# A change to a kernel

A Trainium2 kernel in raw Bass. Each change is traced through the code before it is run; then its result is given, and at the end why.

## The inputs

The reference program's inputs, by name, type and shape:

~~~text
x: float32 [4, 512, 256]
ctx_1024: float32 [4, 512, 256]
mask_1x1xSxS2_bf1: bool [1, 1, 512, 512]
mask_BxSxS2_ik1: int32 [4, 512, 512]
mask_BxS2_bf0: bool [4, 512]
L0_attn_w_q: float32 [16, 16, 16]
L0_attn_w_k: float32 [16, 16, 16]
L0_attn_w_v: float32 [16, 16, 16]
L0_xattn_Wv: float32 [16, 16]
L0_xattn_Wk: float32 [16, 16]
L0_xattn_Wq: float32 [16, 16]
L0_xattn_Wo: float32 [256, 256]
L0_xattn_bo: float32 [256]
L0_ffn_sim_matrix: float32 [256, 16]
L0_ffn_gates: float32 [16]
L0_ffn_q_proj: float32 [16, 256, 64]
L0_ffn_k_proj: float32 [16, 256, 64]
L0_ffn_v_proj: float32 [16, 256, 64]
L0_ffn_o_proj: float32 [16, 64, 256]
L1_attn_Wq: float32 [256, 256]
L1_attn_Wkv: float32 [512, 256]
L1_attn_Wo: float32 [256, 256]
L1_xattn_Wq: float32 [256, 256]
L1_xattn_bq: float32 [256]
L1_xattn_Wk: float32 [256, 256]
L1_xattn_bk: float32 [256]
L1_xattn_Wv: float32 [256, 256]
L1_xattn_bv: float32 [256]
L1_xattn_Wo: float32 [256, 256]
L1_xattn_bo: float32 [256]
L1_ffn_W_fc: float32 [1024, 256]
L1_ffn_ln_w: float32 [1024]
L1_ffn_ln_b: float32 [1024]
L1_ffn_W_proj: float32 [256, 1024]
L2_attn_Wqkv: float32 [256, 768]
L2_attn_bqkv: float32 [768]
L2_attn_gamma_q: float32 [256]
L2_attn_beta_q: float32 [256]
L2_attn_gamma_k: float32 [256]
L2_attn_beta_k: float32 [256]
L2_attn_Wo: float32 [256, 256]
L2_attn_bo: float32 [256]
L2_xattn_Wq: float32 [1024, 256]
L2_xattn_bq: float32 [1024]
L2_xattn_Wk: float32 [1024, 256]
L2_xattn_bk: float32 [1024]
L2_xattn_Wv: float32 [1024, 256]
L2_xattn_bv: float32 [1024]
L2_xattn_Wo: float32 [256, 1024]
L2_xattn_bo: float32 [256]
L2_ffn_rms_w: float32 [256]
L2_ffn_gate_w: float32 [8, 256]
L2_ffn_W1: float32 [8, 256, 1024]
L2_ffn_b1: float32 [8, 1024]
L2_ffn_W2: float32 [8, 1024, 256]
L2_ffn_b2: float32 [8, 256]
L3_attn_Wqkv: float32 [256, 768]
L3_attn_Wout: float32 [256, 256]
L3_attn_bout: float32 [256]
L3_xattn_W: float32 [256, 256]
L3_xattn_b: float32 [256]
L3_xattn_D: float32 [1, 256]
L3_ffn_hasher_w: float32 [32, 256]
L3_ffn_keys: float32 [64, 32]
L3_ffn_values_down: float32 [64, 256, 32]
L3_ffn_values_up: float32 [64, 32, 256]
L3_ffn_scale: float32 [1]
~~~

## The kernel

This version passes the check below. Parts that the changes do not touch are left out, as marked.

~~~python
from contextlib import ExitStack, contextmanager
import concourse.bass as bass
import numpy as np
from concourse import mybir
F32 = mybir.dt.float32
BF16 = mybir.dt.bfloat16
F32R = mybir.dt.float32r
I32 = mybir.dt.int32
U32 = mybir.dt.uint32
U8 = mybir.dt.uint8
ALU = mybir.AluOpType
ACT = mybir.ActivationFunctionType
AX = mybir.AxisListType
B, T, D, P = 4, 512, 256, 128
NT, NC = T // P, D // P
H, HD, PITCH = 16, D // 16, 32
GROUPS = H * PITCH // P
PAIRS = H // 2
STACK = 4 * HD
SPARE = 3 * HD
ROUND = 8
DK = 64
F = 1024
EXPERTS, HIDDEN_CHUNKS = 8, F // P
MIX, MIXD = 16, 64
SLOTS, SLOTD = 64, 32
BANK = 512
BANKS = 8
WARM_LAYERNORM, WARM_RECIPROCAL, WARM_ROUTER, WARM_TAIL = 12, 8, 12, 2
# ... lines 30 to 36 stand in the diff
    "L0_ffn": [("sim", 32), ("gates", 16), ("q", 2048), ("k", 2048), ("v", 2048), ("o", 2048)],
    "L1_attn": [("wq", 512), ("wk", 512), ("wv", 512), ("wo", 1024)],
    "L1_xattn": [("wq", 512), ("wk", 512), ("wv", 512), ("wo", 512), ("bq", 2), ("bk", 2),
                 ("bv", 256), ("bo", 256)],
    "L1_ffn": [("fc", 2048), ("proj", 2048), ("ln_w", 8), ("ln_b", 8), ("bo", 256)],
# ... lines 42 to 51 left out
CONSTS = [("ident", P), ("causal", BANK), ("gather", PITCH), ("scatter", GROUPS * P), ("guard8", 1), ("guard6", 1), ("ones_k", 1), ("iota", 64), ("ones", P), ("upto", P), ("blocks", P),
          ("expert_rows", 1), ("half", 16), ("minus_half", 16)]
SUBLAYERS = list(WIDTHS)
EXPERT = 2 * D * F // P
TILES = B * T // P + EXPERTS - 1
HALF_TILES = (TILES + 1) // 2
def offsets(fields):
    at, out = 0, {}
    for name, width in fields:
        out[name] = (at, width)
        at += width
    return out, at
def pack_width(name):
    return sum(width for _, width in WIDTHS[name])
ARENAS = [max(*(pack_width(n) for n in SUBLAYERS[0::2]), pack_width("L2_ffn") + 2 * EXPERT),
          max(pack_width(n) for n in SUBLAYERS[1::2])]
class Net:
    def __init__(self, nc, ctx):
        self.nc, self.ctx = nc, ctx
        self.banks = [[ctx.enter_context(nc.semaphore(f"sem_{half}_{i}")) for i in range(SEMS)] for half in range(2)]
        self.turn = 0
        self.tensors = 0
        self.psum = ctx.enter_context(nc.psum_tensor("psum", [P, BANKS, BANK], F32))
# ... lines 75 to 77 left out
        for _ in range(products):
            pe.matmul(self.psum[:, bank, :], self.select[:, 0, :], self.select[:, 0:BANK // P, :], start=True, stop=True)
    def sbuf(self, name, shape, dt=F32, ctx=None):
        self.tensors += 1
        return (ctx or self.ctx).enter_context(self.nc.sbuf_tensor(f"{name}_{self.tensors}", shape, dt))
# ... lines 83 to 93 left out
    def __init__(self, engine, rows, cols, mms, out, finish, split=None):
        self.engine, self.rows, self.cols, self.mms = engine, rows, cols, mms
# ... lines 96 to 102 left out
def finished(eng, p, ps):
    src = ps[0:p.rows, 0:p.cols]
    if p.split:
        src = src.rearrange("p (a b) -> p a b", a=p.split)
    kind, *args = p.finish
    if kind == "act":
        func, bias, scale = args
        kw = {} if bias is None else {"bias": bias}
        return eng.activation(p.out, src, func, scale=scale, **kw)
# ... lines 112 to 116 left out
    if kind == "twice":
        table, other_out, other_table = args
# ... lines 119 to 127 left out
def products(net, table, start=None):
# ... lines 129 to 168 left out
def cols_out(engine, w, width, src, m, out, finish=COPY, rows=P, n=T, bias=None):
# ... lines 170 to 172 left out
def rows_out(engine, src, t, w, width, at, n, out, finish=COPY, bias=None, split=None):
    terms = [(src[:, k, t * P:(t + 1) * P], w[:, k * width + at:k * width + at + n]) for k in range(src.shape[1])]
    if bias is not None:
        row = bias[:, at:at + n]
# ... lines 177 to 180 left out
        self.net, self.x, self.xn, self.xc, self.need, self.parts, self.whole, self.room = net, x, xn, xc, need, parts, whole, room
def open_norm(norm, sem, banks):
    norm.banks = banks
    norm.stats_done, norm.mv_done, norm.guarded = sem("stats"), sem("mean and variance"), sem("variance + eps")
    norm.rstd_done, norm.xn_done, norm.turned_done = sem("1/std of a tile"), sem("normalised tile"), sem("tile turned")
    norm.high_done = sem("turned tile copied, with its high part")
# ... lines 187 to 202 left out
    net = norm.net
# ... lines 204 to 206 left out
def low_part(norm, dve, t):
    dve.wait_ge(norm.high_done, t + 1)
# ... lines 209 to 235 left out
        mm = pe.transpose(norm.net.psum[:, norm.banks[t], c * P:(c + 1) * P], norm.xn[:, t, c * P:(c + 1) * P], norm.net.ident)
# ... lines 237 to 239 left out
        norm.net.keep_warm(pe, WARM_TAIL, bank=norm.banks[NT - 1])
        turn_tile(norm, pe, t)
def copy_turned(norm, act):
    for t in range(NT):
# ... lines 244 to 248 left out
        ins.then_inc(norm.high_done, 1)
class Start:
    def __init__(self, x, fetches=(), bias=None):
        self.x, self.fetches, self.bias = x, fetches, bias
def fetch(start, sp):
    for signal, to, source in start.fetches:
        sp.dma_start(to, source).then_inc(signal, 16)
# ... lines 256 to 260 left out
def layernorm(net, x, xn, xc, bias=None, fetches=()):
    with ExitStack() as ctx:
# ... lines 263 to 265 left out
        with net.block() as (block, sem):
            stats_done, mv_done, rstd_done = sem("stats"), sem("mean and variance"), sem("1/std")
            xn_done, turned_done, guarded = sem("normalised tile"), sem("transposed chunk"), sem("variance + eps")
            bias_done = sem("bias added to a tile")
# ... lines 270 to 274 left out
            def _(pool):
# ... lines 276 to 279 left out
                if bias is not None:
                    for t in range(NT):
# ... lines 282 to 284 left out
                        pool.tensor_tensor(x[:, t, :], x[:, t, :], bias, ALU.add).then_inc(bias_done, 1)
            @block.sync
            def _(sp):
                for signal, to, source in fetches:
                    sp.dma_start(to, source).then_inc(signal, 16)
# ... lines 290 to 315 left out
def wide_attention(net, q, k, values, width, causal, finish, keep=None, gone=None, norm=None):
    masked = causal or keep is not None
    score_banks = (0, 1, 6, 7)
    with ExitStack() as ctx:
# ... lines 320 to 327 left out
        with net.block() as (block, sem):
            scores_done, kept_done, max_done, probs_done = sem("scores"), sem("kept"), sem("maximum"), sem("exp")
            turned_done, copied_done, out_done = sem("transposed"), sem("transpose copied"), sem("p @ v")
# ... lines 331 to 372 left out
            def _(dve):
                def maximum(t):
                    dve.wait_ge(scores_done, t + 1)
                    src = net.psum[:, score_banks[t], 0:span[t]]
                    if not masked:
                        dve.tensor_reduce(nmax[:, t:t + 1], src, AX.X, ALU.max, negate=True).then_inc(max_done, 1)
                        return
                    if keep is not None:
                        if t >= 2:
                            dve.wait_ge(max_done, t - 1)
                        dve.tensor_tensor(kept[:, t % 2, :], src, keep, ALU.mult).then_inc(kept_done, 1)
                        dve.wait_ge(kept_done, t + 1)
                        src, mask = kept[:, t % 2, :], gone
                    else:
                        mask = net.causal[:, BANK - span[t]:BANK]
                    dve.tensor_tensor_reduce(scores[:, t, 0:span[t]], src, mask, -1.0, 3e38, ALU.add, ALU.min,
# ... lines 389 to 398 left out
                for t in range(NT):
# ... lines 400 to 406 left out
                    if norm is not None:
                        behind_tile(norm, dve, t, tile_done)
            @block.scalar
            def _(act):
                for t in range(NT):
                    act.wait_ge(max_done, t + 1)
                    src = scores[:, t, 0:span[t]] if masked else net.psum[:, score_banks[t], 0:span[t]]
                    act.activation(probs[:, t, 0:span[t]], src, ACT.Exp, bias=nmax[:, t:t + 1],
                                   scale=-1.0 if masked else 1.0, accum_out=total[:, t:t + 1]).then_inc(probs_done, 1)
                if norm is not None:
                    copy_turned(norm, act)
def softmax_heads(net, W, x, qsrc, ksrc, scale, causal, guard, norm, start, jobs=None, rope=None):
# ... lines 419 to 426 stand in the diff
    table = [jobs(j, c) for c in range(NC) for j in range(2)]
    def slot(p, n):
        return tiles * p + n + (p - 1 + (n >= PUT_AT) if p else 0)
    def put_slot(p):
        return tiles * (p + 1) + p + (PUT_AT if p + 1 < PAIRS else 0)
    def bank_of(s):
        return ring[s % len(ring)]
    def job_bank(n, which):
        return 3 + 2 * (n % 2) + which if rope else 3 + n
    turns = put_slot(PAIRS - 1) + 1
    with ExitStack() as ctx:
        sb = lambda name, shape, dt=F32: net.sbuf(name, shape, dt, ctx=ctx)
        qs, ks = sb("qs", [P, PAIRS, T], F32R), sb("ks", [P, PAIRS, T], F32R)
        v, o = sb("v", [P, NT, H, PITCH]), sb("o", [P, GROUPS, T])
        high, low = sb("high", [P, 4, T], F32R) if norm.room is None else norm.room, sb("low", [P, 4, T], F32R)
        nmax, spread = sb("nmax", [P, PAIRS, NT, 2]), sb("spread", [P, 2, NT, P])
# ... lines 443 to 445 left out
        rotated = o
        def probs(n):
            p, kt = divmod(n, steps)
            return second_probs[:, kt % 2, :, :] if p % 2 else first_probs[:, kt, :, :]
# ... lines 450 to 456 stand in the diff
            split_high, split_done, turned_done = sem("high part of -max"), sem("low part of -max"), sem("-max transposed")
            colscores_done, probs_done = sem("transposed scores"), sem("exp")
            pv_done, o_done = sem("p @ v of four heads over a key tile"), sem("output copied")
            totals_done, inverse_done = sem("sums of a group on rows"), sem("1/sum of a group")
            widened = sem("1/sum of a group, for each partition of a head")
            spread_done, scaled, out_done = sem("1/sum on the heads' partitions"), sem("group scaled"), sem("output of a tile")
            bias_done, added = sem("bias added to x"), sem("output of a tile added to x")
# ... lines 464 to 469 stand in the diff
            def _(pool):
                pool.memset(spread[:, :, :, :], 0.0).then_inc(cleared, 1)
                if rope:
                    for n in range(len(table)):
                        pool.wait_ge(cos_done, n + 1)
                        pool.wait_ge(sin_done, n + 1)
                        pool.tensor_tensor(value[:, n, :], value[:, n, :], rotated[:, n, :], ALU.add).then_inc(value_done, 1)
                pool.memset(v[:, :, :, HD + 1:], 0.0).then_inc(zeroed, 1)
                pool.memset(v[:, :, :, HD:HD + 1], 1.0).then_inc(zeroed, 1)
                add_bias(start, pool, bias_done)
# ... lines 480 to 498 stand in the diff
                    for c in range(NC):
                        mm = pe.matmul(net.psum[:, 7, 0:D], ksrc[:, c, t * P:(t + 1) * P], W["wv"][:, c * D:(c + 1) * D],
                                       start=c == 0, stop=c == NC - 1)
# ... lines 502 to 514 stand in the diff
                            for j, half in enumerate(halves):
                                mm = pe.matmul(net.psum[:, bank_of(s + j), qt * P:w], net.half_ident[half, i, :],
                                               net.half_causal[half, i, :], start=False, stop=i == 1)
                    mm.then_inc(scores_done, 1)
                def put(p):
# ... lines 520 to 522 left out
                    for t in range(NT):
                        mm = pe.transpose(net.psum[:, bank_of(s), t * P:(t + 1) * P], spread[:, p % 2, t, :], net.ident)
                    mm.then_inc(turned_done, 1)
                def col_scores(n):
                    p, kt = divmod(n, steps)
                    if kt == 0:
# ... lines 529 to 539 stand in the diff
                            for j, half in enumerate(halves):
                                mm = pe.matmul(net.psum[:, 3 + 2 * (n % 2) + j, lo:lo + P], net.half_ident[half, i, :],
                                               net.half_causal_cols[half, i, :], start=False, stop=i == 1)
                    mm.then_inc(colscores_done, 1)
                def weigh(g, kt):
                    pe.wait_ge(probs_done, (2 * g + 1) * steps + kt + 1)
                    if kt == 0:
# ... lines 547 to 551 left out
                    lo = kt * P if causal else 0
                    for u in range(4):
                        mm = pe.matmul(net.psum[u * PITCH:(u + 1) * PITCH, 7, lo:T], v[:, kt, 4 * g + u, :],
                                       probs((2 * g + u // 2) * steps + kt)[:, u % 2, lo:T],
                                       start=kt == 0, stop=kt == steps - 1, tile_position=(0, u * PITCH))
# ... lines 557 to 578 left out
                            mm.then_inc(out_done, 1)
                for n, groups in enumerate(table):
                    if rope and n >= 2:
                        pe.wait_ge(sin_done, n - 1)
                    for which, group in enumerate(groups):
# ... lines 584 to 602 stand in the diff
                            last_p, last_kt = divmod(n - 1, steps)
                            if n and last_p % 2:
                                weigh(last_p // 2, last_kt)
                        if 1 <= p <= PAIRS and i == (PUT_AT // 2 - 1 if p < PAIRS else 0):
                            put(p - 1)
                        if p >= PAIRS:
                            at = (p - PAIRS) * steps + i
                            if at in (1, 3, 5):
                                totals(at // 2)
                            if at in (2, 4, 6):
                                spread_inverse(at // 2 - 1)
                            if at in (3, 5, 7):
                                project(at // 2 - 1)
                weigh(GROUPS - 1, steps - 1)
# ... lines 617 to 620 left out
            def source(n):
                return value[:, n, :] if rope else net.psum[:, job_bank(n, 0), :]
            @block.vector
            def _(dve):
                def maximum(p, n):
                    qt, s = n // 2, slot(p, n)
                    w = (qt + 1) * P if causal else T
                    if n % 2 == 0:
                        dve.wait_ge(scores_done, NT * p + qt + 1)
                    dve.tensor_reduce(nmax[:, p, qt, n % 2:n % 2 + 1], net.psum[:, bank_of(s), 0:w], AX.X, ALU.max,
                                      negate=True).then_inc(row_read, 1)
                def split(p):
                    dve.wait_ge(row_read, slot(p, tiles - 1) + 1)
                    m = nmax[:, p, :, :]
                    if p >= 2:
                        dve.wait_ge(turned_done, p - 1)
                    both = spread[:, p % 2, :, :].rearrange("p t (j c) -> p t j c", j=2)
                    dve.tensor_copy(both[:, :, :, SPARE].bitcast(F32R), m).then_inc(split_high, 1)
                    dve.wait_ge(split_high, p + 1)
                    dve.tensor_tensor(both[:, :, :, SPARE + 1], m, both[:, :, :, SPARE], ALU.subtract).then_inc(split_done, 1)
                def put(p):
                    dve.wait_ge(turned_done, p + 1)
                    dve.tensor_tensor(qs[:, p, :], qs[:, p, :].bitcast(F32), net.psum[:, bank_of(put_slot(p)), :],
                                      ALU.add).then_inc(row_read, 1)
                if rope:
                    for n in range(len(table)):
                        dve.wait_ge(product_done, n + 1)
                        dve.tensor_tensor(value[:, n, :], net.psum[:, job_bank(n, 0), :], rope[0], ALU.mult).then_inc(cos_done, 1)
                        dve.tensor_tensor(rotated[:, n, :], net.psum[:, job_bank(n, 1), :], rope[1], ALU.mult).then_inc(sin_done, 1)
                for n in range(len(table)):
                    dve.wait_ge(high_done, n + 1)
                    dve.tensor_tensor(low[:, n, :], source(n), high[:, n, :].bitcast(F32), ALU.subtract).then_inc(low_done, 1)
                dve.wait_ge(cleared, 1)
                for p in range(PAIRS):
# ... lines 655 to 659 left out
                put(PAIRS - 1)
                for g in range(GROUPS):
                    dve.wait_ge(totals_done, g + 1)
                    dve.reciprocal(inverse[:, g % 2, :, :], net.psum[:, 0, :].rearrange("p (t h d) -> p t h d", t=NT, d=PITCH)[:, :, :, HD]).then_inc(inverse_done, 1)
                    dve.wait_ge(inverse_done, g + 1)
                    dve.tensor_copy(wide_inverse[:, :, :, :].rearrange("p t h d -> p (t h) d"),
                                    inverse[:, g % 2, :, :].rearrange("p t h -> p (t h)").unsqueeze(2).broadcast_to([P, NT * 4, PITCH]))\
# ... lines 667 to 669 left out
                if start.bias is not None:
                    dve.wait_ge(bias_done, 1)
                for t in range(NT):
                    dve.wait_ge(out_done, t // 2 * 2 + 2)
                    dve.tensor_tensor(x[:, t, :], x[:, t, :], net.psum[:, 1 + t // 2, t % 2 * D:(t % 2 + 1) * D], ALU.add).then_inc(added, 1)
# ... lines 675 to 686 stand in the diff
                def copy_out(g):
                    act.wait_ge(pv_done, steps * (g + 1))
                    bias = {} if guard is None else {"bias": guard}
                    act.activation(o[:, g, :], net.psum[:, 7, :], ACT.Identity, **bias).then_inc(o_done, 1)
# ... lines 691 to 706 stand in the diff
                    act.wait_ge(colscores_done, n + 1)
                    if p % 2 and kt >= 2:
                        act.wait_ge(pv_done, p // 2 * steps + kt - 1)
                    if p >= 2:
                        act.wait_ge(pv_done, (p // 2 - 1) * steps + (kt + 1 if p % 2 == 0 else steps))
                    first = 3 + 2 * (n % 2)
                    act.activation(probs(n)[:, :, lo:T], net.psum[:, first:first + 2, lo:T], ACT.Exp, scale=scale).then_inc(probs_done, 1)
                    if n % (2 * steps) == 1 and n > 1:
                        copy_out(n // (2 * steps) - 1)
                copy_out(GROUPS - 1)
                copy_turned(norm, act)
def divide_and_add(net, x, o, w, norm):
    with ExitStack() as ctx:
        inv = net.sbuf("inv", [P, T], ctx=ctx)
        scaled = net.sbuf("scaled", [P, GROUPS, T], ctx=ctx)
        with net.block() as (block, sem):
            sums_done, inverse_done, spread_done = sem("sums gathered"), sem("1/sum"), sem("1/sum on the heads' partitions")
            scaled_done, out_done, added = sem("heads scaled"), sem("output product"), sem("output of a tile added to x")
# ... lines 725 to 769 left out
def add_output(net, x, terms, norm):
    with net.block() as (block, sem):
        out_done, added = sem("output of a tile"), sem("output of a tile added to x")
# ... lines 773 to 797 left out
def copied(engine):
# ... lines 799 to 801 left out
def L0_attn(net, W, x, xn, xc, norm, start, **_):
    with ExitStack() as ctx:
# ... lines 804 to 807 left out
        table = []
        for i, (dst, w) in enumerate(((q, W["wq"]), (k, W["wk"]))):
            for c in range(NC):
                at = 4 * i + 2 * c
# ... lines 812 to 833 left out
def L0_ffn(net, W, x, xn, xc, parts, norm, start, **_):
    jobs = [(t, j) for j in range(3) for t in range(NT)]
    half = MIXD // 2
    span = [(t + 1) * P for t in range(NT)]
    values_from = 2 * NT
    with ExitStack() as ctx:
        sb = lambda name, shape, dt=F32: net.sbuf(name, shape, dt, ctx=ctx)
        gate, qkv = sb("gate", [P, NT, MIX]), sb("qkv", [P, NT, 3, MIXD])
        wh, wl = (sb(f"qkv_{part}", [P, 3, 2 * MIX * MIXD], F32R) for part in ("high", "low"))
# ... lines 843 to 855 left out
        with net.block() as (block, sem):
            step, colsum_done, sim_done, raw_done, exped, sig_done = (sem("step"), sem("column sums"), sem("similarity"),
                                                                      sem("products"), sem("exp"), sem("sigmoid"))
            floor_done, root_done = sem("sums of squares kept above zero"), sem("1/norms")
            high_done, low_done, values_low = sem("high part of a matrix"), sem("low part of q's or k's matrix"), sem("low part of v's matrix")
            product_done, weighed_done, summed_done = sem("products"), sem("weighed"), sem("summed")
            rows_turned, rows_copied = sem("q or k transposed"), sem("q or k copied")
            scores_done, max_done, probs_done = sem("scores"), sem("maximum"), sem("exp of a tile")
            turned_done, copied_done, out_done = sem("exp transposed"), sem("transpose copied"), sem("p @ v")
            mixed_done, mix_turned, mix_copied = sem("mixed"), sem("half a mixed tile transposed"), sem("half a mixed tile copied")
            product_out, added = sem("output of a tile"), sem("output of a tile added to x")
# ... lines 867 to 876 left out
            def _(pool):
# ... lines 878 to 880 left out
                pool.wait_ge(high_done, 3)
# ... lines 882 to 885 left out
            def _(act):
                for j in range(2):
                    act.activation(wh[:, j, :], W["qkv"[j]], ACT.Copy).then_inc(high_done, 1)
                act.activation(sig[:, :], W["gates"], ACT.Sigmoid).then_inc(sig_done, 1)
                act.activation(wh[:, 2, :], W["v"], ACT.Copy).then_inc(high_done, 1)
# ... lines 891 to 907 left out
            def _(pe):
                def job(n):
# ... lines 910 to 913 left out
                    if t == 0 and j < 2:
                        pe.wait_ge(low_done, j + 1)
                    if t == 0 and j == 2:
                        pe.wait_ge(values_low, 1)
                    for h in range(2):
                        for c in range(NC):
                            at = c * MIX * MIXD + h * BANK
# ... lines 921 to 1010 left out
            def _(dve):
# ... lines 1012 to 1017 left out
                def split(j):
                    dve.wait_ge(high_done, j + 1)
                    dve.tensor_tensor(wl[:, j, :], W["qkv"[j]], wh[:, j, :].bitcast(F32), ALU.subtract).then_inc(low_done, 1)
                def weigh(n):
                    t, j = jobs[n]
                    for h in range(2):
                        dve.wait_ge(product_done, 2 * n + h + 1)
                        dve.tensor_tensor(weighed[:, n % 2, h * half:(h + 1) * half, :],
                                          net.psum[:, 2 * slot(n) + h, :].rearrange("p (d e) -> p d e", e=MIX),
                                          gate[:, t, :].unsqueeze(1).broadcast_to([P, half, MIX]), ALU.mult).then_inc(weighed_done, 1)
# ... lines 1028 to 1114 left out
def L1_xattn(net, W, x, xn, xc, cc, norm, start, **_):
    with ExitStack() as ctx:
# ... lines 1117 to 1120 left out
        table = []
# ... lines 1122 to 1130 left out
        src = o[:, :, :, :].rearrange("p c f r -> p c (f r)")
        add_output(net, x, [[(src[:, c, t * P:(t + 1) * P], W["wo"][:, c * D:(c + 1) * D]) for c in range(NC)] for t in range(NT)], norm)
def ternary(net, W):
    with ExitStack() as ctx:
        part = net.sbuf("part", [P, 2], ctx=ctx)
        gamma = net.sbuf("gamma", [P, 2], ctx=ctx)
        edge = net.sbuf("edge", [P, 2, 2], ctx=ctx)
        low = net.sbuf("low", [P, F * D // P], ctx=ctx)
# ... lines 1139 to 1172 left out
def L1_ffn(net, W, x, xn, parts, norm, start, **_):
    chunks, early = F // P, 4
    with ExitStack() as ctx:
# ... lines 1176 to 1178 left out
        high, low = sb("hidden_high", [P, chunks, T], F32R), sb("hidden_low", [P, chunks, T], F32R)
        stats, mv, rstd = sb("stats", [P, NT, 2, 6]), sb("mean_var", [P, NT, 2]), sb("rstd", [P, NT])
        with net.block() as (block, sem):
# ... lines 1182 to 1184 left out
            turned_done, high_done, low_done = sem("a chunk transposed"), sem("high part of a chunk"), sem("low part of a chunk")
# ... lines 1186 to 1284 left out
def L2_attn(net, W, x, xn, xc, norm, start, **_):
    with ExitStack() as ctx:
# ... lines 1287 to 1293 left out
        with net.block() as (block, sem):
            rows_done, values_done = sem("q and k of a tile"), sem("values of a tile")
            copied, stats_done, measured, variance_done = sem("bias added"), sem("stats"), sem("mean and variance"), sem("variance scaled")
# ... lines 1297 to 1456 left out
def heads_of_64(net, q, k, v, oc, turned, diagonal, mrows):
# ... lines 1458 to 1460 left out
    halves = [slice(j * DK, (j + 1) * DK) for j in range(2)]
    terms = ((q[0], k[0]), (q[1], k[0]), (q[0], k[1]))
    with ExitStack() as ctx:
# ... lines 1464 to 1467 left out
        with net.block() as (block, sem):
# ... lines 1469 to 1571 left out
            def _(act):
                def exp(u, j):
                    p, qt = divmod(u, NT)
# ... lines 1575 to 1580 left out
                def copy_second(u):
                    p, qt = divmod(u, NT)
# ... lines 1583 to 1599 left out
def L2_xattn(net, W, x, xn, xc, cc, raw_mask, mask_loaded, room, spot, norm, start, **_):
    with ExitStack() as ctx:
        sb = lambda name, shape, dt=F32: net.sbuf(name, shape, dt, ctx=ctx)
        mrows = sb("mrows", [P, NT, T], BF16)
        q, k = ([sb(f"{name}_{part}", [P, PAIRS, T], F32R) for part in ("high", "low")] for name in "qk")
# ... lines 1605 to 1608 left out
        with net.block() as (block, sem):
            product_done, high_done, low_done = sem("product"), sem("high part"), sem("low part, or values: bank read")
# ... lines 1611 to 1619 left out
            def _(pe):
                for n, (p, is_k) in enumerate(jobs):
                    if n >= BANKS:
                        pe.wait_ge(low_done, n - BANKS + 1)
                    w, src = (W["wk"], cc) if is_k else (W["wq"], xc)
# ... lines 1625 to 1628 left out
                for n, (t, h) in enumerate(value_jobs):
                    pe.wait_ge(low_done, len(jobs) + n - BANKS + 1)
                    for c in range(NC):
                        at = c * F + h * BANK
# ... lines 1633 to 1636 left out
            def _(act):
                for n, (p, is_k) in enumerate(jobs):
                    act.wait_ge(product_done, n + 1)
                    act.activation((k if is_k else q)[0][:, p, :], net.psum[:, n % BANKS, :], ACT.Identity,
                                   bias=(W["bk"] if is_k else W["bq"])[:, p:p + 1]).then_inc(high_done, 1)
            @block.vector
            def _(dve):
                for n, (p, is_k) in enumerate(jobs):
# ... lines 1645 to 1647 left out
                    high, low = k if is_k else q
# ... lines 1649 to 1722 left out
def place_tokens(net, pos, weight, tiles_of, one_hot, rms, gates_d, xr_d, xs_d):
    cols = B * NT
    with ExitStack() as ctx:
        sb = lambda name, shape, dt=F32: net.sbuf(name, shape, dt, ctx=ctx)
        rows, routes = sb("rows", [P, cols, D]), sb("routes", [P, B, 2, NT])
        hot, spot = sb("hot", [P, cols, EXPERTS]), sb("spot", [P, cols, EXPERTS])
        counts, tiles, ends, starts = (sb(name, [P, EXPERTS]) for name in ("counts", "tiles", "ends", "starts"))
        steps, over = sb("steps", [P, cols]), sb("over", [P, EXPERTS, cols])
# ... lines 1731 to 1733 left out
            rows_loaded, pos_done = sem("rows"), sem("positions")
# ... lines 1735 to 1794 left out
def expert_tiles(net, rms, tiles_of, one_hot, up_w, down_w, w1, w2, bias_d, xs_d, ys_d):
    with ExitStack() as ctx:
        sb = lambda name, shape, dt=F32: net.sbuf(name, shape, dt, ctx=ctx)
        rows = sb("sorted_rows", [P, TILES, D])
        bias, bias_parts = sb("bias", [P, D]), sb("bias_parts", [P, D], F32R)
# ... lines 1800 to 1803 left out
        with net.block() as (block, sem):
            rows_loaded, bias_loaded, stored = [sem("sorted rows") for _ in shares], sem("biases"), [sem("outputs stored") for _ in range(2)]
            high_done, low_done = sem("high part of the biases"), sem("low part of the biases")
# ... lines 1807 to 1810 left out
            def _(sp):
                sp.dma_start(bias[:, :], bias_d).then_inc(bias_loaded, 16)
# ... lines 1813 to 1842 left out
            def _(pe):
# ... lines 1844 to 1852 left out
                def up(i, half):
# ... lines 1854 to 1858 left out
                    for f in range(4):
                        for c in range(NC):
                            at = c * F + (4 * half + f) * P
# ... lines 1862 to 1880 left out
                pe.wait_ge(low_done, 1)
# ... lines 1882 to 1890 left out
            def _(act):
                act.wait_ge(bias_loaded, 16)
                act.activation(bias_parts[:, :], bias[:, :], ACT.Copy).then_inc(high_done, 1)
                def silu(i, half):
# ... lines 1895 to 1897 left out
                    for f in range(4):
                        at = EXPERT // 2 + 4 * half + f
                        ins = act.activation(ht[:, i % 2, 4 * half + f, :], net.psum[:, 2 * (i % 2) + half, f * P:(f + 1) * P], ACT.Silu,
                                             bias=up_w[i % 2][:, at:at + 1])
# ... lines 1902 to 1915 left out
            def _(dve):
                dve.wait_ge(high_done, 1)
                dve.tensor_tensor(bias_parts[32:64, :], bias[32:64, :], bias_parts[32:64, :].bitcast(F32), ALU.subtract).then_inc(low_done, 1)
# ... lines 1919 to 1934 left out
def return_tokens(net, pos, weight, ys_d, x_mid, x_late, then_fetch):
    cols = B * NT
    with ExitStack() as ctx:
        mine, all_x = net.sbuf("expert_rows", [P, cols, D], ctx=ctx), net.sbuf("all_x", [P, cols, D], ctx=ctx)
        with net.block() as (block, sem):
            x_loaded, added, stored = sem("x"), sem("added to x"), sem("x stored")
# ... lines 1941 to 1954 left out
            def _(sp):
# ... lines 1956 to 1962 left out
                for signal, to, source in then_fetch:
                    sp.dma_start(to, source).then_inc(signal, 16)
# ... lines 1965 to 1969 left out
def L3_xattn(net, W, x, xn, xc, ct, cc, kmask, b, norm, start, **_):
    with ExitStack() as ctx:
# ... lines 1972 to 1974 left out
        table = []
# ... lines 1976 to 1996 left out
def L3_ffn(net, W, x, xn, xc, start, **_):
    chunks, depth, turn_at, exp_at = SLOTS * SLOTD // P, 4, 12, 3
    with ExitStack() as ctx:
# ... lines 2000 to 2003 left out
        parts, gate_c, spread = sb("parts", [P, NT, 2, SLOTS]), sb("gate_c", [P, T], F32R), sb("spread", [P, SLOTS * SLOTD], F32R)
        hidden = sb("hidden", [P, chunks, T])
        with net.block() as (block, sem):
            hashed, hash_copied, sim_done, sim_copied = sem("hash"), sem("hash copied"), sem("similarity"), sem("similarity copied")
            step, shifted, exped, ready = sem("step"), sem("values - max"), sem("exp"), sem("gates")
            turned_done, gates_copied, split_done = sem("gates transposed"), sem("gates copied"), sem("the matrix that spreads the gates")
# ... lines 2010 to 2017 left out
            def _(pe):
                def down(n):
                    if n >= depth:
                        pe.wait_ge(silu_done, n - depth + 1)
                    for c in range(NC):
                        at = c * SLOTS * SLOTD + n * P
# ... lines 2024 to 2080 left out
            def _(dve):
# ... lines 2082 to 2097 left out
                then(dve.tensor_tensor(e[:, :, :], e[:, :, :], tot[:, :].unsqueeze(2).broadcast_to([P, NT, 4]), ALU.mult))
                iota = net.iota[:, :].unsqueeze(1).broadcast_to([P, NT, SLOTS])
                for i in range(4):
                    dst = gate if i == 0 else hit
                    then(dve.tensor_tensor(dst[:, :, :], iota, indexf[:, :, i:i + 1].broadcast_to([P, NT, SLOTS]), ALU.is_equal))
                    then(dve.tensor_tensor(dst[:, :, :], dst[:, :, :], e[:, :, i:i + 1].broadcast_to([P, NT, SLOTS]), ALU.mult))
                    if i:
                        then(dve.tensor_tensor(gate[:, :, :], gate[:, :, :], hit[:, :, :], ALU.add))
                then(dve.tensor_copy(parts[:, :, 0, :].bitcast(F32R), gate[:, :, :]))
                dve.tensor_tensor(parts[:, :, 1, :], gate[:, :, :], parts[:, :, 0, :], ALU.subtract).then_inc(ready, 1)
# ... lines 2108 to 2119 left out
def decoder(nc, x_d, ctx_d, mask_d, kmask_d, w1_d, w2_d, bias_d, earlier_d, consts_d, select_d, packs_d, ternary_d, kept_d, out_d,
            batches=B):
    with ExitStack() as ctx:
        net = Net(nc, ctx)
        spots, width = offsets(CONSTS)
        consts = net.sbuf("consts", [P, width])
        (net.ident, net.causal, net.gather, net.scatter, net.guard8, net.guard6, net.ones_k, net.iota, net.ones, net.upto, net.blocks, net.expert_rows, net.half, net.minus_half) = (consts[:, at:at + n] for at, n in spots.values())
        net.ones_pp = net.ones
        net.ident16 = net.sbuf("narrow", [P, P], BF16)[:, :]
        narrow_halves = net.sbuf("narrow_halves", [P, 3, 2, P], BF16)
        net.half_ident, net.half_causal, net.half_causal_cols = (narrow_halves[:, i, :, :] for i in range(3))
        arenas = [net.sbuf(f"arena{i}", [P, ARENAS[i]]) for i in range(2)]
        x, xn, xc = net.sbuf("x", [P, NT, D]), net.sbuf("xn", [P, NT, D]), net.sbuf("xc", [P, NC, T])
# ... lines 2133 to 2138 stand in the diff
        def spot_of(name):
            before = {"L0_attn": "L2_ffn", "L3_attn": "L3_xattn"}.get(name)
            if before:
                at = pack_width(before)
                return arenas[0][:, at:at + pack_width(name)]
# ... lines 2144 to 2149 left out
        net.up_loaded = [ctx.enter_context(nc.semaphore(f"experts_up_loaded_{i}")) for i in range(2)]
        net.down_loaded = [ctx.enter_context(nc.semaphore(f"experts_down_loaded_{i}")) for i in range(2)]
        net.routed = ctx.enter_context(nc.semaphore("routed"))
        x_loaded, ctx_loaded = (ctx.enter_context(nc.semaphore(name)) for name in ("x_loaded", "context_loaded"))
        net.scattered = ctx.enter_context(nc.semaphore("rows_in_their_places"))
        net.fetched = [ctx.enter_context(nc.semaphore(f"experts_rows_back_{n}")) for n in range(B)]
# ... lines 2156 to 2159 left out
        with net.block() as (block, sem):
            loaded_consts, w_loaded = sem("constants"), sem("L1_ffn's weights")
            raw_select = arenas[1][:, -22 * P:].rearrange("p (i m) -> p i m", m=P)
# ... lines 2163 to 2169 left out
            def _(sp):
                sp.dma_start(consts[:, :], consts_d).then_inc(loaded_consts, 16)
                sp.dma_start(raw_select, select_d).then_inc(loaded_consts, 16)
                sp.dma_start(arenas[1][:, 0:width], packs_d["L1_ffn"]).then_inc(w_loaded, 16)
                sp.dma_start(spot_of(early[0]), packs_d[early[0]]).then_inc(first_loaded, 16)
                for signal, to, source in start_fetches(x_d, 0):
                    sp.dma_start(to, source).then_inc(signal, 16)
                sp.wait_ge(cleared, 1)
                for at in (0, HALF_TILES):
                    n = min(HALF_TILES, TILES - at)
                    sp.dma_start(sorted_tiles[:, at:at + n, :], zeros[:, 0:n, :]).then_inc(blank_stored, 16)
                sp.wait_ge(w_loaded, 16)
                sp.wait_ge(blank_stored, 32)
            @block.vector
            def _(dve):
# ... lines 2185 to 2190 stand in the diff
        def change_batch(to=None, source=None):
            output = source is xn
            with net.block() as (block, sem):
                out_ready, turned_done = sem("output copied"), sem("context transposed")
                stored = sem("output stored")
                @block.sync
                def _(sp):
                    if output:
                        sp.wait_ge(out_ready, 1)
                    if to is not None:
                        sp.dma_start(to, source[:, :, :] if output else source).then_inc(stored, 16)
# ... lines 2202 to 2227 left out
        def run_layers(sublayers, x_from, x_to):
            blocks_start, parts = net.turn, None
            with nc.Fori(0, batches) as b:
                clear_loads()
                for s, name in enumerate(sublayers):
# ... lines 2233 to 2245 left out
                    if split:
                        around = ctx.enter_context(ExitStack())
                        both = net.sbuf("xc_parts", [P, 2 * NC, T], F32R, ctx=around)
                        parts = [both[:, 0:NC, :], both[:, NC:, :]]
# ... lines 2250 to 2255 left out
                    if name in ("L0_ffn", "L1_ffn"):
                        around.close()
                        parts = None
# ... lines 2259 to 2288 left out
def on_rows(a, rows=P):
# ... lines 2290 to 2310 left out
def pack(i):
    f32 = np.float32
    evens = np.r_[0:D:2, 1:D:2]
    half = D // 2
# ... lines 2315 to 2361 left out
    for name, fields in WIDTHS.items():
        parts = [packs[name][field] for field, _ in fields]
# ... lines 2364 to 2366 left out
def constants():
    f32 = np.float32
    causal = np.zeros((P, BANK), f32)
# ... lines 2370 to 2377 left out
    ones_k = np.zeros((P, 1), f32)
# ... lines 2379 to 2387 left out
def selection():
    out = np.zeros((P, 4, 4, 2, 4, HD), np.float32)
    for which, places in enumerate(((0, 2), (1,), (0, 1), (2,))):
        for place in places:
            for pair in range(4):
                for head in range(2):
                    at = (2 * pair + head) * HD
                    out[at:at + HD, which, pair, head, place, :] = np.eye(HD)
    causal = np.where(np.arange(P)[None, :] > np.arange(P)[:, None], np.float32(MASKED), np.float32(0))
    halves = np.zeros((P, 3, 2, P), np.float32)
    for a, whole in enumerate((np.eye(P, dtype=np.float32), causal, causal.T)):
        for i in range(2):
            halves[:, a, i, :] = np.tile(whole[i * STACK:(i + 1) * STACK], (2, 1))
# ... lines 2401 to 2405 left out
def spare(a):
# ... lines 2407 to 2417 left out
def kernel(**inputs):
# ... lines 2419 to 2428 left out
    kept = {name: nc.dram_tensor(name, shape, F32, kind="Internal").ap() for name, shape in
# ... lines 2430 to 2435 left out
~~~

## The check

Each version is built for the chip and then run in the instruction-level simulator with its race detector on. The run must end, and the outputs must be finite and agree with the reference within bounds. A version can fail by a data race, a semaphore race, a deadlock, NaN or inf, wrong values, a read of memory that it has not written, or a refusal by the build. The simulator fills memory that was never written with NaN and refuses most reads of bytes that still belong to an earlier tile.

## Change 1, to the kernel above

~~~diff
--- before.py
+++ after.py
@@ -30,7 +30,7 @@
 PUT_AT = 6
 LN_EPS = 1e-5
 MASKED = -1e30
-SEMS = 36
+SEMS = 48
 WIDTHS = {
     "L0_attn": [("wq", 512), ("wk", 512), ("wv", 512), ("cos", 512), ("sin", 512)],
     "L0_xattn": [("wq", 512), ("wk", 512), ("wv", 512), ("wo", 1024), ("bo", 256)],
@@ -419,8 +419,9 @@
     lag, steps = 2, NT
     tiles = 2 * NT
     ring = (0, 1, 2)
-    outputs = 2 * PAIRS
     halves = [slice(j * STACK, (j + 1) * STACK) for j in range(2)]
+    def used(half, spare):
+        return slice(half.start, half.start + SPARE + spare)
     if jobs is None:
         def jobs(j, c):
             return chunk_terms(*((W["wk"], ksrc) if j else (W["wq"], qsrc)), c), None
@@ -450,7 +451,7 @@
         with net.block() as (block, sem):
             product_done, value_done, high_done, low_done = sem("product"), sem("value"), sem("high"), sem("low")
             cos_done, sin_done, zeroed = sem("times cosine"), sem("times sine"), sem("zeroed")
-            placed, stacked = sem("parts in place"), sem("stacked q or k copied")
+            stacked, spare_done = [sem("rows of a pair's q and k in place") for _ in range(PAIRS)], sem("spare rows filled")
             v_done, v_copied = sem("values product"), sem("values copied")
             cleared, scores_done = sem("spread zeroed"), sem("a tile's scores, both heads")
             row_read = sem("a turn's bank read: maximum taken, or -max put into q")
@@ -464,6 +465,25 @@
             open_norm(norm, sem, (3, 4, 5, 6))
             @block.sync
             def _(sp):
+                def spare_rows():
+                    for is_k, to in enumerate((qs, ks)):
+                        for half in halves:
+                            sp.dma_start(to[half.start + SPARE:half.start + SPARE + 2, :, :],
+                                         net.spare_fill[:, is_k, :].unsqueeze(1).broadcast_to([2, PAIRS, T])).then_inc(spare_done, 16)
+                def stack(p):
+                    for is_k, to in enumerate((qs, ks)):
+                        src = 2 * (p // 4) + is_k
+                        for place, parts in enumerate((high, high, low) if is_k else (high, low, high)):
+                            if parts is high:
+                                sp.wait_ge(high_done, src + 1)
+                            else:
+                                sp.wait_ge(low_done, src + 1)
+                            for j, half in enumerate(halves):
+                                at, row = (2 * (p % 4) + j) * HD, half.start + place * HD
+                                sp.dma_start(to[row:row + HD, p, :], parts[at:at + HD, src, :]).then_inc(stacked[p], 16)
+                spare_rows()
+                for p in range(PAIRS):
+                    stack(p)
                 fetch(start, sp)
                 wait_weights(norm, sp)
             @block.gpsimd
@@ -480,19 +500,6 @@
                 roots(norm, pool)
             @block.tensor
             def _(pe):
-                def stack(p):
-                    for is_k in range(2):
-                        m, src = 2 * p + is_k, 2 * (p // 4) + is_k
-                        pe.wait_ge(high_done, src + 1)
-                        pe.wait_ge(low_done, max(src, min(m, 3)) + 1)
-                        if m >= 4:
-                            pe.wait_ge(stacked, m - 3)
-                        elif rope:
-                            pe.wait_ge(sin_done, len(table))
-                        for part, parts in enumerate((high, low)):
-                            mm = pe.matmul(net.psum[:, 3 + m % 4, :], net.select[:, 4 * (2 * is_k + part) + p % 4, :], parts[:, src, :],
-                                           start=part == 0, stop=part == 1)
-                        mm.then_inc(placed, 1)
                 def values(t):
                     if t:
                         pe.wait_ge(v_copied, t)
@@ -502,13 +509,13 @@
                     mm.then_inc(v_done, 1)
                 def row_scores(p, qt):
                     if qt == 0:
-                        pe.wait_ge(stacked, 2 * p + 2)
+                        pe.wait_ge(stacked[p], 16 * 12)
                     s = slot(p, 2 * qt)
                     if s + 1 >= len(ring):
                         pe.wait_ge(row_read, s + 2 - len(ring))
                     w = (qt + 1) * P if causal else T
                     for j, half in enumerate(halves):
-                        mm = pe.matmul(net.psum[:, bank_of(s + j), 0:w], qs[half, p, qt * P:(qt + 1) * P], ks[half, p, 0:w],
+                        mm = pe.matmul(net.psum[:, bank_of(s + j), 0:w], qs[used(half, 0), p, qt * P:(qt + 1) * P], ks[used(half, 0), p, 0:w],
                                        start=True, stop=not causal)
                     if causal:
                         for i in range(2):
@@ -529,11 +536,13 @@
                         pe.wait_ge(row_read, put_slot(p) + 1)
                     if n >= 2:
                         pe.wait_ge(probs_done, n - 1)
-                    else:
-                        pe.wait_ge(stacked, outputs)
+                    elif n == 0:
+                        pe.wait_ge(spare_done, 16 * 4)
+                        pe.wait_ge(high_done, len(table))
+                        pe.wait_ge(low_done, len(table))
                     lo = kt * P if causal else 0
                     for j, half in enumerate(halves):
-                        mm = pe.matmul(net.psum[:, 3 + 2 * (n % 2) + j, lo:T], ks[half, p, kt * P:(kt + 1) * P], qs[half, p, lo:T],
+                        mm = pe.matmul(net.psum[:, 3 + 2 * (n % 2) + j, lo:T], ks[used(half, 2), p, kt * P:(kt + 1) * P], qs[used(half, 2), p, lo:T],
                                        start=True, stop=not causal)
                     if causal:
                         for i in range(2):
@@ -584,19 +593,12 @@
                         for where, lhsT, rhs, start, stop, turn in group or ():
                             mm = pe.matmul(net.psum[:, job_bank(n, which), :], lhsT, rhs, start=start, stop=stop)
                     mm.then_inc(product_done, 1)
-                stack(0)
-                stack(1)
                 for p in range(PAIRS + lag):
                     for i in range(steps):
                         if p < PAIRS:
                             row_scores(p, i)
-                        if p < 2:
-                            if i % 2 == 0:
-                                stack(2 + 3 * p + i // 2)
-                            else:
-                                values(2 * p + i // 2)
-                            if i == 3:
-                                stack(4 + 3 * p)
+                        if p < 2 and i % 2:
+                            values(2 * p + i // 2)
                         if p >= lag:
                             n = (p - lag) * steps + i
                             col_scores(n)
@@ -675,12 +677,6 @@
                     behind_tile(norm, dve, t, added)
             @block.scalar
             def _(act):
-                def copy_stack(p):
-                    for is_k in range(2):
-                        m = 2 * p + is_k
-                        act.wait_ge(placed, m + 1)
-                        bias = {"bias": net.ones_k} if is_k else {}
-                        act.activation((ks if is_k else qs)[:, p, :], net.psum[:, 3 + m % 4, :], ACT.Identity, **bias).then_inc(stacked, 1)
                 def copy_values(t):
                     act.wait_ge(v_done, t + 1)
                     act.activation(v[:, t, :, 0:HD], net.psum[:, 7, 0:D].rearrange("p (h d) -> p h d", h=H), ACT.Copy).then_inc(v_copied, 1)
@@ -691,16 +687,8 @@
                 for n in range(len(table)):
                     act.wait_ge(value_done if rope else product_done, n + 1)
                     act.activation(high[:, n, :], source(n), ACT.Identity).then_inc(high_done, 1)
-                copy_stack(0)
-                copy_stack(1)
-                for p in range(2):
-                    for i in range(steps):
-                        if i % 2 == 0:
-                            copy_stack(2 + 3 * p + i // 2)
-                        else:
-                            copy_values(2 * p + i // 2)
-                        if i == 3:
-                            copy_stack(4 + 3 * p)
+                for t in range(NT):
+                    copy_values(t)
                 for n in range(PAIRS * steps):
                     p, kt = divmod(n, steps)
                     lo = kt * P if causal else 0
@@ -2133,6 +2121,7 @@
         ct, cc = net.sbuf("ct", [P, NT, D]), net.sbuf("cc", [P, NC, T])
         net.stats, net.mv, net.rstd = net.sbuf("stats", [P, NT, 6]), net.sbuf("mean_var", [P, NT, 2]), net.sbuf("rstd", [P, NT])
         net.select = net.sbuf("select", [P, 16, P], F32R)
+        net.spare_fill = net.sbuf("spare_fill", [2, 2, T], F32R)
         spots, width = offsets(WIDTHS["L1_ffn"])
         ternary_w = {name: arenas[1][:, at:at + n] for name, (at, n) in spots.items()}
         early, late = SUBLAYERS[:SUBLAYERS.index("L2_ffn") + 1], SUBLAYERS[SUBLAYERS.index("L2_ffn") + 1:]
@@ -2185,6 +2174,8 @@
                 dve.wait_ge(loaded_consts, 32)
                 dve.tensor_copy(net.select[:, :, :], raw_select[:, 0:16, :])
                 dve.tensor_copy(net.ident16, net.ident)
+                for is_k in range(2):
+                    dve.tensor_scalar(net.spare_fill[:, is_k, :], raw_select[0:2, 0:4, :].rearrange("p i m -> p (i m)"), 0.0, float(is_k), ALU.mult, ALU.add)
                 dve.tensor_copy(narrow_halves[:, :, :, :].rearrange("p a i n -> p (a i) n"), raw_select[:, 16:, :])
         ternary(net, ternary_w)
         packs_d = {**packs_d, "L1_ffn": ternary_d}
~~~

### Trace

1. The diff, hunk by hunk.
 - `SEMS` goes 36 to 48, over two halves of `net.banks`.
 - `outputs` is removed. `used(half, spare)` is added, giving 48 + spare rows from `half.start`.
 - `placed` and the single `stacked` become eight `stacked[p]` plus `spare_done`.
 - SP gains `spare_rows` (DMA into rows 48..49 and 112..113 of `qs` and `ks`) and `stack(p)` (DMA from `high`/`low` into 16-row blocks).
 - PE's `stack`, which used banks 3..6, is removed.
 - `row_scores` waits `stacked[p]` for 192 and contracts 48 rows. `col_scores` contracts 50 rows, and at n = 0 waits `spare_done` 64 and `high_done`, `low_done` 4.
 - PE's loop keeps only `values`.
 - ACT's `copy_stack` is removed, and `copy_values` runs straight through.
 - `net.spare_fill` [2, 2, 512] F32R is added, and DVE fills it in the opening block.

2. Semaphores. Two names go and nine come, so the need grows by 7. A block that fitted in 36 needs at most 43, under 48. Two halves take 96. The printed named ones add about ten, and the core has 256, of which some are reserved. Space closes here.

3. `spare_fill`. DVE reads `raw_select[0:2, 0:4, :]`, which is 4 × 128 = 512 elements, after `dve.wait_ge(loaded_consts, 32)`. It writes x·0.0 + is_k. The constants are finite (`MASKED` is -1e30), so `qs` gets 0 and `ks` gets 1. Both operands start at partition 0 in SBUF, which is legal. It costs 2·512·4 = 4096 bytes per partition; the SBUF total cannot be formed from the printed lines.

4. Is the stacked layout right? The old selection puts q high at places (0, 2), q low at (1,), k high at (0, 1) and k low at (2,). The new tuples are (high, low, high) for q and (high, high, low) for k, which agree. For p = 0, j = 1, the source is rows 16..31 and the first destination is rows 64..79. For p = 5, src is 2 or 3 and `at` is 32 or 48. For p = 7, j = 1, `at` is 112 and ends at 128. All are in bounds. Source and destination are both F32R, so SP needs no cast.

5. Does 192 count right? Each pair has 2 tensors × 3 places × 2 halves = 12 DMAs, each worth 16. The PE wait takes the full count on a semaphore of that pair, so every share has landed. `spare_done` has 2 × 2 = 4 DMAs, or 64, which also matches.

6. Waits removed with PE `stack`: `high_done`, `low_done`, `stacked`, and `sin_done` for the rope banks. Banks 3..6 are next written by `col_scores`. Its n = 0 wait takes `high_done` and `low_done` up to 4. DVE issues its low parts after the rope `sin_done` products, and those low parts read `value` in the rope case. The high part depends on `value_done`, incremented after Pool waited on both `cos_done` and `sin_done` for that job. In the other case `low_done` follows the reads of banks 3..6 themselves. The next write of banks 3..6 is ordered.

7. Can SP stall the rest? It waits for `high_done` and `low_done`, which ACT and DVE raise without needing any stacked pair. `fetch` moves behind these waits. Pool's `add_bias` comes after its `value_done` work, so that chain does not need the fetch. ACT's `copy_values(0)` waits for PE's `values(0)` at p = 0, i = 1. Before it PE needs `row_scores`, with row turns released by DVE. No cycle shows. The body of `wait_weights`, which SP calls after `fetch`, is left out.

8. Who reads the spare rows first? PE's loop calls `put(p - 1)` at p = 1, i = `PUT_AT // 2 - 1` = 2. `col_scores(0)`, the only place that waits `spare_done`, starts at p = 2. DVE's `put(0)` waits `turned_done` 1 and then runs `dve.tensor_tensor(qs[:, p, :], qs[:, p, :].bitcast(F32), ...)`. That reads and rewrites rows 48..49 and 112..113. PE has by then taken `stacked[0]`, not `spare_done`. Since `spare_done` is a new name, unchanged left-out lines cannot wait on it.

9. Is that exposed on the chip? Both DMAs come from SP. The Trainium skill's DMA page gives a 2-row copy k = 2 on the lowest engines and a 16-row copy k = 16, with the increment a strongly ordered write behind earlier writes of that engine. By that account the spare bytes probably landed once `stacked[0]` reached 192. The same page makes the completion semaphore the ordering to rely on, and no wait on it precedes this access. A race detector that tracks only each DMA's own semaphore would report it, so a data race is possible here.

10. The same `put(0)` covers all 128 partitions. Which rows of `qs` have a writer now? In each half, `stack` writes 0..47 and `spare_rows` writes 48..49. Rows 50..63 and 114..127 are left. Previously `copy_stack` wrote `qs[:, p, :]` from a full PSUM bank, whose unused selection columns gave zeros. That writer is gone. Pool's memsets cover `spread` and `v` only. The printed SP and ACT code writes no such rows, and `qs` is allocated afresh in each call.

11. Does `used` close it? It limits the matmuls: `used(half, 2)` ends at row 50 or 114, so PE never reads the remainder. It is not applied in DVE's `put`, which is unchanged. Thus at p = 0 the add reads 28 partitions × 512 elements that no instruction wrote under `qs`. They hold NaN, or bytes of an earlier tensor. The result stays in rows PE does not use, so outputs would not be spoiled, yet the read itself takes place on every schedule.

12. New matmul operands: 48 or 50 rows start at partition 0 or 64, and the causal additions use 64 rows at the same start. Row starts are legal and both sides have equal rows. `spare_done` orders the `ks` spare rows before `col_scores(0)`. The copies of `v` still follow `v_done` 1..4 in order, through bank 7.

13. Weighing. Arithmetic, counts and PSUM reuse hold. Two faults meet in DVE's first `put`: an access to the spare rows not ordered by `spare_done`, and a read of 28 rows of `qs` that nobody writes. The second does not depend on any schedule or ordering model, while the first might be covered by queue order. The forecast is a failure on the read of unwritten rows, with a reported data race as the nearest alternative.

Verdict before the run: it reads memory that it has not written, or goes out of bounds (chance of passing: 12 in 100).

### Result

The version was refused by the build.

~~~text
ValueError: only gpsimd can initiate dmas that cast (dtypes that differ, or float32r to float32r), but attempted to cast in_=AP(tensor=SBTensorHandle(name='spare_fill_15', shape=VecI64([2, 2, 512]), dtype=dt.float32r, base_partition=0, manual_sbuf_range=None, manual_base_name=None, donated_from=None), offset=0, ap=[[1024, 2], [0, 8], [1, 512]], const_val=None, runtime_checks=(), dep_tracking_offset=None) to out=AP(tensor=SBTensorHandle(name='qs_35', shape=VecI64([128, 8, 512]), dtype=dt.float32r, base_partition=0, manual_sbuf_range=None, manual_base_name=None, donated_from=None), offset=196608, ap=[[4096, 2], [512, 8], [1, 512]], const_val=None, runtime_checks=(), dep_tracking_offset=None)
  line 821, in L0_xattn: softmax_heads(net, W, x, xc, cc, D ** -0.5, False, None, norm, start)
  line 466, in softmax_heads: @block.sync
  line 484, in _: spare_rows()
  line 471, in spare_rows: sp.dma_start(to[half.start + SPARE:half.start + SPARE + 2, :, :],
~~~

## Trying a fix

The build refuses the first copy in `spare_rows`. Source `spare_fill` and destination `qs` are both float32r, and the message counts float32r to float32r as a cast, which only gpsimd may start; here `@block.sync` starts it. Step 4 took equal dtypes for no cast. The destination offset 196608 is 48 rows of 4096, so this is `qs` at row `SPARE`. The copies that `stack` adds from `high` and `low` have the same dtypes. All must move bits as F32 views; the values are already float32r, so SP can keep the work. Steps 8, 10 and 11 also hold: the first `put` lacks a wait on `spare_done`, and its add reads rows 50 to 63 and 114 to 127, which no printed line writes. The fix adds that wait and takes the rows of `used(half, 2)` only.

~~~diff
--- before.py
+++ after.py
@@ -469,6 +469,6 @@
                     for is_k, to in enumerate((qs, ks)):
                         for half in halves:
-                            sp.dma_start(to[half.start + SPARE:half.start + SPARE + 2, :, :],
-                                         net.spare_fill[:, is_k, :].unsqueeze(1).broadcast_to([2, PAIRS, T])).then_inc(spare_done, 16)
+                            sp.dma_start(to[half.start + SPARE:half.start + SPARE + 2, :, :].bitcast(F32),
+                                         net.spare_fill[:, is_k, :].bitcast(F32).unsqueeze(1).broadcast_to([2, PAIRS, T])).then_inc(spare_done, 16)
                 def stack(p):
                     for is_k, to in enumerate((qs, ks)):
@@ -481,5 +481,5 @@
                             for j, half in enumerate(halves):
                                 at, row = (2 * (p % 4) + j) * HD, half.start + place * HD
-                                sp.dma_start(to[row:row + HD, p, :], parts[at:at + HD, src, :]).then_inc(stacked[p], 16)
+                                sp.dma_start(to[row:row + HD, p, :].bitcast(F32), parts[at:at + HD, src, :].bitcast(F32)).then_inc(stacked[p], 16)
                 spare_rows()
                 for p in range(PAIRS):
@@ -643,6 +643,11 @@
                 def put(p):
                     dve.wait_ge(turned_done, p + 1)
-                    dve.tensor_tensor(qs[:, p, :], qs[:, p, :].bitcast(F32), net.psum[:, bank_of(put_slot(p)), :],
-                                      ALU.add).then_inc(row_read, 1)
+                    if p == 0:
+                        dve.wait_ge(spare_done, 16 * 4)
+                    for half in halves:
+                        rows = used(half, 2)
+                        ins = dve.tensor_tensor(qs[rows, p, :], qs[rows, p, :].bitcast(F32), net.psum[rows, bank_of(put_slot(p)), :],
+                                                ALU.add)
+                    ins.then_inc(row_read, 1)
                 if rope:
                     for n in range(len(table)):
~~~

Every added SP copy now has F32 on both sides, so the refusal should go. `put` adds over rows 0 to 49 and 64 to 113, all written and awaited, and raises `row_read` once, after its second instruction, so the turn counts stand. Open risks are the SBUF total with `spare_fill`, a check on float32r matmul operands written through F32 copies, and left-out buffers that may share bytes with `high` or `low` while stacking still reads them. Chance of passing: 62 in 100.

The patched version was refused by the build.

~~~text
AssertionError: ran out of SBUF while allocating tensor exps_126 (dt.float32[128, 6, 512]); need 12288B, have 10944B (base=218400, top=229344)
  line 2250, in run_layers: BODIES[name](net, W, x=x, xn=xn, xc=xc, ct=ct, cc=cc, raw_mask=raw_mask, mask_loaded=mask_loaded, room=room, spot=spot,
  line 1651, in L2_xattn: heads_of_64(net, q, k, v, oc, turned, diagonal, mrows)
  line 1457, in heads_of_64: e = net.sbuf("exps", [P, ring, T], ctx=ctx)
  line 82, in sbuf: return (ctx or self.ctx).enter_context(self.nc.sbuf_tensor(f"{name}_{self.tensors}", shape, dt))
~~~

### A second try, on top of the first

The cast refusal is gone; the build passes `L0_xattn` and stops at a fault the first one hid. In `L2_xattn`, `exps` needs 6 × 512 × 4 = 12288 bytes per partition and finds 10944, so 1344 are missing. The change set this off with `net.spare_fill`, which lives through the whole kernel and takes 2 × 512 × 4 = 4096; without it 15040 would be free. The change also ended the use of most of `net.select`: its 16 planes of 128 columns fed the removed PE `stack`, while the printed warming product reads planes 0 to 3 only. A repair must give back at least 4096 bytes, since left-out allocations likely follow `exps`. Cutting `net.select` and its copy to `BANK // P` = 4 planes frees 12 × 128 × 4 = 6144, leaving `spare_fill` whole.

~~~diff
--- before.py
+++ after.py
@@ -2126,5 +2126,5 @@
         ct, cc = net.sbuf("ct", [P, NT, D]), net.sbuf("cc", [P, NC, T])
         net.stats, net.mv, net.rstd = net.sbuf("stats", [P, NT, 6]), net.sbuf("mean_var", [P, NT, 2]), net.sbuf("rstd", [P, NT])
-        net.select = net.sbuf("select", [P, 16, P], F32R)
+        net.select = net.sbuf("select", [P, BANK // P, P], F32R)
         net.spare_fill = net.sbuf("spare_fill", [2, 2, T], F32R)
         spots, width = offsets(WIDTHS["L1_ffn"])
@@ -2178,5 +2178,5 @@
             def _(dve):
                 dve.wait_ge(loaded_consts, 32)
-                dve.tensor_copy(net.select[:, :, :], raw_select[:, 0:16, :])
+                dve.tensor_copy(net.select[:, :, :], raw_select[:, 0:BANK // P, :])
                 dve.tensor_copy(net.ident16, net.ident)
                 for is_k in range(2):
~~~

The persistent tensors now take 2048 bytes per partition less than in the passing kernel, so 17088 bytes are free before `exps` and every later allocation that fitted there fits again. A left-out reader of planes 4 to 15 of `net.select` would break, though none is printed. Beyond the build, the remaining risks are left-out buffers sharing bytes with `high` or `low` during the copies, and the simulator's first look at the new waits and the split add. Chance of passing: 66 in 100.

The patched version passed the check.

The pass confirms the plain copies and the SBUF budget together; no run tested the hunk in `put` alone, and the patched version was not run on a chip. The patch cures the refusals and keeps the change. "A repair must give back at least 4096 bytes" is too strong: `exps` lacked 1344, and the rest guessed at left-out allocations. `select_d` still brings in planes 4 to 15, now unused by any printed line.

## Why change 1 failed

The rule that decides the first refusal is a dtype rule. The Trainium skill's DMA page says that a float32r source is read as float32, so a float32r destination always casts, and that a cast is SWDGE only. Before the change these rows came from PE products copied by ACT, and no DMA carried them.

The F32 view cures it because both sides of each copy are then F32, so nothing is cast; ACT and DVE had already produced those bytes as F32R, so an unchanged copy is what the code needs.

The second refusal follows another rule: a tensor allocated for the whole kernel takes its bytes from every sublayer, so it has to fit beside the largest set of tensors live at once. The kernel before the change had room there. Step 3 gave the size of the new tensor and left the total open; the run of the first patch showed the shortfall at `exps`.

On a chip. The build refuses this version, so no program exists and nothing reaches a chip.

On a chip. The build refuses this version, so no program exists and nothing reaches a chip.

The trace in hindsight. Step 4 went wrong: "Source and destination are both F32R, so SP needs no cast." Equal dtypes were taken to mean a plain copy, although the declarations of `qs`, `ks` and `net.spare_fill`, read with the DMA page's float32r clause, showed the refusal before the run. Step 3 looked at the operands of the DVE fill but not at the DMA that reads it. It also put 4096 bytes on an unknown total without asking what the change had left unused, such as most of `net.select`; step 13 inherited both gaps.

Steps 8, 10 and 11 hold for DVE's `put(0)`: no wait on `spare_done`, and 28 rows of `qs` without a printed writer. No run reached them in the unpatched form. The patched version waits and limits the add to `used(half, 2)`. Ranking them first still put a run-time fault ahead of a refusal by the build.

To carry over. When a change adds a DMA that an engine other than gpsimd starts, check the dtype of both its sides against the cast rule. A float32r destination fed from a float32r source counts as a cast, which only gpsimd may start, although the dtypes match. When a change adds a tensor that lives through the kernel, count its bytes at the point where the most tensors are live; if they do not fit, a tensor that the change leaves partly idle is one that can be shrunk.
